# A change to a kernel

A Trainium2 kernel in raw Bass. Each change is traced through the code before it is run; then its result is given, and at the end why.

## The inputs

The reference program's inputs, by name, type and shape:

~~~text
x: float32 [32, 128, 128]
ctx_1024: float32 [32, 77, 128]
mask_1x1xSxS2_ik0: int32 [1, 1, 128, 77]
L0_xattn_W_q: float32 [128, 128]
L0_xattn_b_q: float32 [128]
L0_xattn_W_k: float32 [128, 128]
L0_xattn_b_k: float32 [128]
L0_xattn_W_v: float32 [128, 128]
L0_xattn_b_v: float32 [128]
L0_xattn_W_o: float32 [128, 128]
L0_xattn_b_o: float32 [128]
L0_ffn_Wp: float32 [128, 128]
L0_ffn_sim_matrix: float32 [8, 128]
L0_ffn_temperature: float32 []
L0_ffn_W1: float32 [8, 128, 512]
L0_ffn_b1: float32 [8, 512]
L0_ffn_W2: float32 [8, 512, 128]
L0_ffn_b2: float32 [8, 128]
~~~

## The kernel

This version passes the check below. Parts that the changes do not touch are left out, as marked.

~~~python
import concourse.bass as bass
from concourse import mybir
from contextlib import ExitStack
import math
def xattn_moe_kernel(nc, x, ctx, mask, w_q, b_q, w_k, b_k, w_v, b_v, w_o, b_o,
                     w_p, sim, temp, w1, b1, w2, b2, out):
    f32, bf16, i32, u32 = mybir.dt.float32, mybir.dt.bfloat16, mybir.dt.int32, mybir.dt.uint32
    ALU, ACT, AX = mybir.AluOpType, mybir.ActivationFunctionType, mybir.AxisListType
    NB, S, D = x.shape
    SK = ctx.shape[1]
    NE, _, F = w1.shape
    H = 16
    DH = D // H
    P = 128
    assert S == P and D == P
    NTOK = NB * S
    TOPK = 2
    G = 4
    HG = H // G
    QR = P // G
    HB = 512 // SK
    SCALE = 1.0 / math.sqrt(DH)
    MASKED = -3.0e38
    LN_EPS = 1e-5
    NORM_EPS2 = 1e-24
    FC = F // P
    REGION = NTOK + P
    N_TILES = (NTOK * TOPK + NE * (P - 1)) // P
    SPARE = N_TILES - NTOK * TOPK // P
    ROW = 132
    SKIP = 1 << 20
    RING = 4
    FRING = 8
    N_CONSTS = 15
    AHEAD = 3
    TT = N_TILES + AHEAD
    assert (NE - 1) * FC < 32
    lists = nc.dram_tensor("lists", (NE * REGION + SPARE * P, ROW), f32, kind="Internal").ap()
    results = nc.dram_tensor("results", (TOPK * NTOK, D), f32, kind="Internal").ap()
    est = ExitStack()
    with est:
        def sb(name, shape, dt=f32):
            return est.enter_context(nc.sbuf_tensor(name, shape, dt))
        def sem(name):
            return est.enter_context(nc.semaphore(name))
        identf = sb("identf", [P, P])
# ... lines 47 to 51 left out
        neghalf = sb("neghalf", [P, 1])
        iota_e = sb("iota_e", [P, NE + 1])
        list_base = sb("list_base", [P, NE + 1])
        iota_t = sb("iota_t", [P, TT])
        dests = sb("dests", [P, NB, TOPK], i32)
        fill = sb("fill", [P, ROW])
        wnat = sb("wnat", [P, 5, P])
# ... lines 59 to 106 left out
        mv2 = sb("mv2", [P, 2, 2])
        ve2 = sb("ve2", [P, 2])
        rstd2 = sb("rstd2", [P, 2])
        rows = sb("rows", [P, RING, TOPK, ROW])
# ... lines 111 to 126 left out
        slots = sb("slots", [P, RING, TOPK], i32)
        cnt = sb("cnt", [P, NE])
        cnti = sb("cnti", [P, NE], i32)
        ntil_i = sb("ntil_i", [P, NE], i32)
        ntil = sb("ntil", [P, NE])
        ones8 = sb("ones8", [P, NE])
        cum = sb("cum", [P, NE])
        start9 = sb("start9", [P, NE + 1])
        cmp = sb("cmp", [P, TT, NE + 1])
        texp = sb("texp", [P, TT])
        rbase = sb("rbase", [P, TT])
        tab_w = sb("tab_w", [P, TT], i32)
        bias_at = sb("bias_at", [P, TT])
        tab_b = sb("tab_b", [P, TT], i32)
        tab_r = sb("tab_r", [P, TT], i32)
        tmin = sb("tmin", [P, TT])
        fill_r = sb("fill_r", [P, NE], i32)
        expd = sb("expd", [P, NB])
        den = sb("den", [P, NB])
        p1 = sb("p1", [P, NB])
        p2 = sb("p2", [P, NB])
        xt = sb("xt", [P, FRING, ROW])
# ... lines 149 to 153 left out
        CH = 4
        YRING = 4
        ys = sb("ys", [P, YRING, TOPK, CH, D])
        warm = sb("warm", [P, 1])
        def on_pool(b):
            return b % 8 in (2, 5, 7)
        def summed_before(b, pool):
            return sum(on_pool(n) == pool for n in range(b))
        ps_s = est.enter_context(nc.psum_tensor("ps_s", [P, 3, 512], f32))
        ps_t = est.enter_context(nc.psum_tensor("ps_t", [P, 2, 512], f32))
        ps_a = est.enter_context(nc.psum_tensor("ps_a", [P, 512], f32))
        ps_b = est.enter_context(nc.psum_tensor("ps_b", [P, 512], f32))
        ps_o = est.enter_context(nc.psum_tensor("ps_o", [P, 512], f32))
        l_w, l_sim, l_bqk, l_mask, l_rows, l_w1, l_w2, l_b2 = (
            sem(n) for n in ("l_w", "l_sim", "l_bqk", "l_mask", "l_rows", "l_w1", "l_w2", "l_b2"))
        consts, filled, spare_filled = sem("consts"), sem("filled"), sem("spare_filled")
        wt_done, wt_copied, wpt_copied, simt_copied = (sem(n) for n in ("wt_done", "wt_copied", "wpt_copied", "simt_copied"))
        sim_sqd, sim_inv, sim_dir, simt_done, wgp_done, wgp_copied = (
            sem(n) for n in ("sim_sqd", "sim_inv", "sim_dir", "simt_done", "wgp_done", "wgp_copied"))
# ... lines 173 to 176 left out
        scattered = [sem(f"scattered{r}") for r in range(RING)]
# ... lines 178 to 181 left out
                 "n2_ready rn_ready ginv_ready gv_ready top_ready idx_ready diff_ready ohs_ready sel_ready selsum_ready "
                 "rank_done rk_ready prod_ready slot_ready").split()
        E = {n: sem(n) for n in names}
        cnt_done, ends_ready, tab_step, tab_ready, p_exp, p_step = (
            sem(n) for n in ("cnt_done", "ends_ready", "tab_step", "tab_ready", "p_exp", "p_step"))
        xt_loaded = [sem(f"xt_loaded{r}") for r in range(FRING)]
        returned = [sem(f"returned{r}") for r in range(FRING)]
        fnames = "xtT_done xtT_ready w1c_ready up_done h_ready act_ready down_done eo_ready".split()
        FE = {n: sem(n) for n in fnames}
        y_loaded = [sem(f"y_loaded{r}") for r in range(YRING)]
        sum1, sum2, weighted, pool_sum1, pool_sum2, stored = (
            sem(n) for n in ("sum1", "sum2", "weighted", "pool_sum1", "pool_sum2", "stored"))
        def known(b):
            return isinstance(b, int)
        def after(eng, s, b):
            assert known(b) or b.min_val >= 0
            if not known(b) or b >= 0:
                eng.wait_ge(s, b + 1)
        def settled(eng):
            eng.nop(nofuse=True)
        def after_dma(eng, ring, b, r, n=16):
            assert known(b) or b.min_val >= r
            if not known(b) or b >= 0:
                eng.wait_ge(ring[r], (b - r) * (n // len(ring)) + n)
        def steps(eng, step, first, last, lo, hi, body=RING):
            n = (hi - lo + 1) // body * body
            for i in range(first, lo):
                step(i, i)
            with eng.Fori(lo, lo + n - body + 1, body) as i0:
                for u in range(body):
                    step(i0 + u, lo + u)
            for i in range(lo + n, last + 1):
                step(i, i)
        def has(i, k, n=NB):
            return not known(i) or 0 <= i + k < n
        def at(ap, b):
            return ap[:, b, :] if known(b) else ap[:, bass.ds(b, 1), :].rearrange("p a n -> p (a n)")
        def fill_lists(eng, experts):
            eng.wait_ge(ends_ready, 1)
            for e in experts:
                row = eng.value_load(fill_r[0:1, e:e + 1], min_val=e * REGION, max_val=e * REGION + NTOK)
                eng.dma_start(lists[bass.ds(row, P), :], fill[:, :]).then_inc(spare_filled, 16)
        block = est.enter_context(nc.Block())
        @block.sync
        def _(sp):
            def step(i, m):
                b, r = i, m % RING
                if has(i, 0):
                    after(sp, E["xn_ready"], b - RING)
                    after(sp, E["xb_ready"], b - RING)
                    sp.dma_start(xin[:, r, :], x[b, :, :] if known(b) else x[bass.ds(b, 1), :, :].rearrange("a s d -> (a s) d")
                                 ).then_inc(x_loaded[r], 16)
                    after(sp, E["cT_done"], b - RING)
                    sp.dma_start(cin[0:SK, r, :], ctx[b, :, :] if known(b) else ctx[bass.ds(b, 1), :, :].rearrange("a s d -> (a s) d")
                                 ).then_inc(c_loaded[r], 16)
            step(0, 0)
            sp.dma_start(wnat[:, 1, :], w_k).then_inc(l_w, 16)
            sp.dma_start(wnat[:, 0, :], w_q).then_inc(l_w, 16)
            sp.dma_start(simn[:, :], sim).then_inc(l_sim, 16)
            sp.dma_start(b1n[:, :], b1.rearrange("e (c f) -> (e c) f", f=P)).then_inc(l_sim, 16)
            sp.dma_start(maski[:, :], mask.rearrange("a b q k -> (a b q) k")).then_inc(l_mask, 16)
            for b in range(1, RING):
                step(b, b)
            sp.dma_start(w1s[:, :].rearrange("p (e f) -> p e f", e=NE), w1.rearrange("e d f -> d e f")).then_inc(l_w1, 16)
            sp.dma_start(w2s[:, :].rearrange("p (e c d) -> p e c d", e=NE, c=FC),
                          w2.rearrange("e (c p) d -> p e c d", p=P)).then_inc(l_w2, 16)
            sp.dma_start(b2s[:, :], b2.rearrange("e d -> (e d)").partition_broadcast(P)).then_inc(l_b2, 16)
            steps(sp, step, RING, NB - 1, RING, NB - 1)
            sp.wait_ge(filled, 1)
            for n in range(SPARE):
                sp.dma_start(lists[NE * REGION + n * P:NE * REGION + (n + 1) * P, :], fill[:, :]).then_inc(spare_filled, 16)
            fill_lists(sp, range(0, NE // 2))
            sp.wait_ge(spare_filled, 16 * (SPARE + NE))
            for r in range(RING):
                sp.wait_ge(scattered[r], NB // RING * 16 * TOPK)
            sp.wait_ge(tab_ready, 1)
            def load_tile(j, m):
                r = m % FRING
                after(sp, FE["xtT_done"], j - FRING)
                after_dma(sp, returned, j - FRING, r)
                row = sp.value_load(tab_r[0:1, j:j + 1] if known(j) else tab_r[0:1, bass.ds(j, 1)],
                                    min_val=0, max_val=NE * REGION + (SPARE - 1) * P)
                sp.dma_start(xt[:, r, :], lists[bass.ds(row, P), :]).then_inc(xt_loaded[r], 16)
            steps(sp, load_tile, 0, N_TILES - 1, FRING, N_TILES - 1, FRING)
            for r in range(FRING):
                sp.wait_ge(returned[r], len(range(r, N_TILES, FRING)) * 16)
            res = results.rearrange("(k c t p) d -> c k p t d", k=TOPK, t=CH, p=P)
            def load_results(c):
                for k in range(TOPK):
                    sp.dma_start(ys[:, c % YRING, k, :, :], res[c, k]).then_inc(y_loaded[c % YRING], 16)
            for c in range(YRING):
                load_results(c)
            for c in range(NB // CH):
                sp.wait_ge(sum2, summed_before(CH * (c + 1), False))
                sp.wait_ge(pool_sum2, summed_before(CH * (c + 1), True))
                if c + YRING < NB // CH:
                    load_results(c + YRING)
                sp.dma_start(out[c * CH:(c + 1) * CH, :, :].rearrange("t p d -> p t d"), x2[:, c * CH:(c + 1) * CH, :]
                             ).then_inc(stored, 16)
            sp.wait_ge(stored, 16 * (NB // CH))
        @block.gpsimd
        def _(pool):
            nc.gpsimd.memset(identf[:, :], 0.0).then_inc(consts, 1)
            nc.gpsimd.memset(onesb[:, :], 1.0).then_inc(consts, 1)
            nc.gpsimd.memset(headmask[:, :], 1.0).then_inc(consts, 1)
            nc.gpsimd.memset(neghalf[:, :], -0.5).then_inc(consts, 1)
            nc.gpsimd.memset(fill[:, :], 0.0).then_inc(consts, 1)
            nc.gpsimd.memset(selsum[:, 0, :], 0.0).then_inc(consts, 1)
            pool.wait_ge(consts, 6)
            nc.gpsimd.affine_select(out=identf[:, :], in_=identf[:, :], compare_op=ALU.not_equal, fill=1.0, base=0,
                                    pattern=[[-1, P]], channel_multiplier=1).then_inc(consts, 1)
            nc.gpsimd.affine_select(out=tri[:, :], in_=onesb[:, :], compare_op=ALU.is_gt, fill=0.0, base=0,
                                    pattern=[[1, P]], channel_multiplier=-1).then_inc(consts, 1)
            nc.gpsimd.affine_select(out=headmask[:, :], in_=headmask[:, :], compare_op=ALU.is_ge, fill=0.0, base=0,
                                    pattern=[[-DH, H]], channel_multiplier=1).then_inc(consts, 1)
            pool.wait_ge(consts, 9)
            nc.gpsimd.affine_select(out=headmask[:, :], in_=headmask[:, :], compare_op=ALU.is_ge, fill=0.0, base=DH - 1,
                                    pattern=[[DH, H]], channel_multiplier=-1).then_inc(consts, 1)
            nc.gpsimd.tensor_copy(identb[:, :], identf[:, :]).then_inc(consts, 1)
            nc.gpsimd.iota(iota_e[:, :], [[1, NE + 1]], base=0, channel_multiplier=0,
                           allow_small_or_imprecise_dtypes=True).then_inc(consts, 1)
            nc.gpsimd.iota(list_base[:, :], [[REGION, NE + 1]], base=0, channel_multiplier=0,
                           allow_small_or_imprecise_dtypes=True).then_inc(consts, 1)
            nc.gpsimd.iota(iota_t[:, :], [[1, TT]], base=0, channel_multiplier=0,
                           allow_small_or_imprecise_dtypes=True).then_inc(consts, 1)
            nc.gpsimd.iota(dests[:, :, :], [[P, NB], [NTOK, TOPK]], base=0, channel_multiplier=1).then_inc(consts, 1)
            nc.gpsimd.iota(fill[:, D:D + 1].bitcast(i32), [[1, 1]], base=SKIP, channel_multiplier=0).then_inc(filled, 1)
            pool.wait_ge(consts, N_CONSTS)
            pool.dma_start(bv[:, :], b_v.partition_broadcast(P)).then_inc(l_rows, 16)
            pool.dma_start(bo_row[:, :], b_o.partition_broadcast(P)).then_inc(l_rows, 16)
            pool.dma_start(tempc[:, :], temp.partition_broadcast(P)).then_inc(l_rows, 16)
            pool.wait_ge(sim_sqd, 1)
            nc.gpsimd.tensor_scalar(sim_n2[:, 1:2], sim_n2[:, 0:1], NORM_EPS2, 1.0, ALU.max, ALU.mult).then_inc(sim_inv, 1)
            pool.wait_ge(sim_inv, 1)
            nc.gpsimd.tensor_tensor(sim_n2[:, 2:3], sim_n2[:, 1:2], neghalf[0:NE, :], ALU.pow).then_inc(sim_inv, 1)
            pool.wait_ge(vzero, 4)
            pool.wait_ge(headmask4_ready, 1)
            def step(i, m):
                if has(i, 2):
                    b, r = i + 2, (m + 2) % RING
                    after(pool, E["ln1"], b)
                    settled(pool)
                    nc.gpsimd.tensor_scalar(ve1[:, r:r + 1], mv1[:, r, 1:2], LN_EPS, 1.0, ALU.add, ALU.mult).then_inc(E["var1"], 1)
                    after(pool, E["var1"], b)
                    after(pool, E["xn_ready"], b - RING)
                    nc.gpsimd.tensor_tensor(rstd1[:, r:r + 1], ve1[:, r:r + 1], neghalf[:, :], ALU.pow).then_inc(E["rs1"], 1)
                if has(i, -4):
                    b, r = i - 4, (m - 4) % 2
                    after(pool, E["sq_ready"], b)
                    settled(pool)
                    nc.gpsimd.tensor_scalar(n2c[:, r:r + 1], n2[:, r:r + 1], NORM_EPS2, 1.0, ALU.max, ALU.mult
                                            ).then_inc(E["n2_ready"], 1)
                    after(pool, E["n2_ready"], b)
                    nc.gpsimd.tensor_tensor(rn[:, r:r + 1], n2c[:, r:r + 1], neghalf[:, :], ALU.pow).then_inc(E["rn_ready"], 1)
                    after(pool, E["rn_ready"], b)
                    after(pool, E["gv_ready"], b - 2)
                    nc.gpsimd.tensor_tensor(ginv[:, r:r + 1], rn[:, r:r + 1], invtemp[:, :], ALU.mult
                                            ).then_inc(E["ginv_ready"], 1)
                if has(i, -5):
                    b, r = i - 5, (m - 5) % RING
                    after(pool, E["dest_ready"], b)
                    after(pool, E["xn2_ready"], b)
                    after(pool, E["slot_ready"], b)
                    settled(pool)
                    for k in range(TOPK):
                        nc.gpsimd.indirect_dma_start(lists, bass.IndirectOffsetOnAxis(ap=slots[:, r, k:k + 1], axis=0),
                                                     rows[:, r, k, :], None).then_inc(scattered[r], 16)
                if has(i, -2):
                    b, r = i - 2, (m - 2) % 2
                    after(pool, E["ln2"], b)
                    settled(pool)
                    nc.gpsimd.tensor_scalar(ve2[:, r:r + 1], mv2[:, r, 1:2], LN_EPS, 1.0, ALU.add, ALU.mult).then_inc(E["var2"], 1)
                    after(pool, E["var2"], b)
                    after(pool, E["xn2_ready"], b - 2)
                    nc.gpsimd.tensor_tensor(rstd2[:, r:r + 1], ve2[:, r:r + 1], neghalf[:, :], ALU.pow).then_inc(E["rs2"], 1)
                    r = (m - 2) % RING
                    after_dma(pool, scattered, b - RING, r, 16 * TOPK)
                    settled(pool)
                    d = dests[:, b, :] if known(b) else dests[:, bass.ds(b, 1), :].rearrange("p a n -> p (a n)")
                    nc.gpsimd.tensor_copy(rows[:, r, :, D:D + 1].rearrange("p k o -> p (k o)").bitcast(i32), d
                                          ).then_inc(E["dest_ready"], 1)
                if has(i, 1):
                    b, r = i + 1, (m + 1) % RING
                    after_dma(pool, x_loaded, b, r)
                    nc.gpsimd.tensor_tensor(at(x2, b), xin[:, r, :], bo[:, :], ALU.add).then_inc(E["xb_ready"], 1)
                if has(i, 2):
                    b, r = i + 2, (m + 2) % 2
                    after(pool, E["k_ready"], b)
                    after(pool, E["s1_done"], b - 2)
                    nc.gpsimd.tensor_tensor(kbd[:, r, :, :], kT[:, r, :].unsqueeze(1).to_broadcast([P, HG, SK]),
                                            headmask4[:, :].unsqueeze(2).to_broadcast([P, HG, SK]), ALU.mult
                                            ).then_inc(E["kbd_ready"], 1)
# ... lines 374 to 376 left out
            steps(pool, step, -1, NB + 4, 6, NB - 3)
            def give_back(j, m):
                r = m % FRING
                after(pool, FE["eo_ready"], j)
                settled(pool)
                nc.gpsimd.indirect_dma_start(results, bass.IndirectOffsetOnAxis(ap=xt[:, r, D:D + 1].bitcast(i32), axis=0),
                                             eo[:, r, :], None, bounds_check=TOPK * NTOK - 1, oob_is_err=False
                                             ).then_inc(returned[r], 16)
            steps(pool, give_back, 0, N_TILES - 1, 0, N_TILES - 1, FRING)
            for c in range(NB // CH):
                mine = [b for b in range(c * CH, (c + 1) * CH) if on_pool(b)]
                pool.wait_ge(weighted, TOPK * summed_before(CH * (c + 1), True))
                for b in mine:
                    nc.gpsimd.tensor_tensor(x2[:, b, :], ys[:, c % YRING, 0, b % CH, :], x2[:, b, :], ALU.add).then_inc(pool_sum1, 1)
                for b in mine:
                    pool.wait_ge(pool_sum1, summed_before(b + 1, True))
                    nc.gpsimd.tensor_tensor(x2[:, b, :], ys[:, c % YRING, 1, b % CH, :], x2[:, b, :], ALU.add).then_inc(pool_sum2, 1)
        @block.tensor
        def _(pe):
            pe.wait_ge(l_w, 16 * 5)
            pe.wait_ge(consts, N_CONSTS)
            for n in range(4):
                last = nc.tensor.transpose(ps_t[:, 0, n * P:(n + 1) * P], wnat[:, n, :], identf[:, :])
            last.then_inc(wt_done, 1)
            nc.tensor.transpose(ps_t[:, 1, 0:P], wnat[:, 4, :], identf[:, :])
            pe.wait_ge(l_sim, 16 * 2)
            nc.tensor.transpose(ps_t[:, 1, P:P + NE * FC], b1n[:, :], identf[0:NE * FC, 0:NE * FC]).then_inc(wt_done, 1)
            pe.wait_ge(wt_copied, 1)
            def scores(r, bank, first=True, last=True):
                h0, nh = bank * HB, min(HB, H - bank * HB)
                groups = range(h0 // HG, (h0 + nh - 1) // HG + 1)
# ... lines 408 to 520 left out
            pe.wait_ge(sim_dir, 1)
            nc.tensor.transpose(ps_o[:, 0:NE], simd[:, :], identf[0:NE, 0:NE]).then_inc(simt_done, 1)
            step(-1, -1)
            pe.wait_ge(simt_copied, 1)
            nc.tensor.matmul(ps_o[:, 0:NE], wnat[:, 4, :], simT[:, :], start=True, stop=True).then_inc(wgp_done, 1)
            pe.wait_ge(mask_ready, 1)
            step(0, 0)
# ... lines 528 to 530 left out
            after(pe, E["selsum_ready"], NB - 1)
            after(pe, E["rk_ready"], NB - 1)
            nc.tensor.matmul(ps_b[:, 0:NE], onesb[:, :], selsum[:, NB % 2, :], start=True, stop=True).then_inc(cnt_done, 1)
            pe.wait_ge(l_w2, 16)
            pe.wait_ge(tab_ready, 1)
            ps_x = [ps_a, ps_b]
            ps_e = [ps_o, ps_s[:, 2, :]]
            def tile(j, m):
                if has(j, 2, N_TILES):
                    r, q = m % 2, (m + 2) % FRING
                    after_dma(pe, xt_loaded, j + 2, q)
                    after(pe, FE["xtT_ready"], j)
                    nc.tensor.transpose(ps_x[r][:, 0:P], xt[:, q, 0:D], identf[:, :]).then_inc(FE["xtT_done"], 1)
                if has(j, 1, N_TILES):
                    r = (m + 1) % 2
                    after(pe, FE["xtT_ready"], j + 1)
                    after(pe, FE["w1c_ready"], j + 1)
                    after(pe, FE["h_ready"], j - 1)
                    for c in range(FC):
                        last = nc.tensor.matmul(ps_s[:, r, c * P:(c + 1) * P], w1c[:, r, c * P:(c + 1) * P], xtT[:, r, :],
                                                start=True, stop=True)
                    last.then_inc(FE["up_done"], 1)
                if has(j, -1, N_TILES):
                    r = (m - 1) % 2
                    b = j - 1
                    e = pe.value_load(tab_w[0:1, b:b + 1] if known(b) else tab_w[0:1, bass.ds(b, 1)],
                                      min_val=0, max_val=(NE - 1) * F)
                    after(pe, FE["act_ready"], j - 1)
                    after(pe, FE["eo_ready"], j - 3)
                    for c in range(FC):
                        last = nc.tensor.matmul(ps_e[r][:, 0:D], hT[:, r, c * P:(c + 1) * P], w2s[:, bass.ds(e + c * D, D)],
                                                start=(c == 0), stop=(c == FC - 1))
                    last.then_inc(FE["down_done"], 1)
            steps(pe, tile, -2, N_TILES, 3, N_TILES - 3, FRING)
        @block.scalar
        def _(act):
# ... lines 567 to 581 left out
            def step(i, m):
                r0, r1 = m % 2, (m + 1) % 2
                if has(i, 0):
                    after(act, E["t3_done"], i - 2)
                    after(act, E["rec_ready"], i - 2)
                    after(act, E["max2"], i)
                    for hd in range(2 * HB, H):
                        c = (hd - 2 * HB) * SK
                        last = nc.scalar.activation(pr[:, r0, hd, :], ps_s[:, 2, c:c + SK], ACT.Exp, bias=mx[:, r0, hd:hd + 1],
                                                    accum_out=sums[:, r0, hd:hd + 1])
                    last.then_inc(E["exp2_done"], 1)
                if has(i, 1):
                    after(act, E["xT_done"], i + 1)
                    after(act, E["q_done"], i - 1)
                    nc.scalar.activation(xT[:, r1, :], ps_a[:, 0:P], ACT.Copy).then_inc(E["xT_ready"], 1)
                if has(i, 2):
                    after(act, E["cT_done"], i + 2)
                    after(act, E["v_done"], i)
                    after(act, E["k_done"], i)
                    nc.scalar.activation(cT[:, r0, :], ps_b[:, 0:SK], ACT.Copy).then_inc(E["cT_ready"], 1)
                if has(i, -1):
                    probs_out(i, 0)
                    probs_out(i, 1)
                if has(i, -3):
                    after(act, E["xn2T_done"], i - 3)
                    after(act, E["g_done"], i - 5)
                    nc.scalar.activation(xn2T[:, r1, :], ps_a[:, 0:P], ACT.Copy).then_inc(E["xn2T_ready"], 1)
                if has(i, 2):
                    after(act, E["k_done"], i + 2)
                    after(act, E["kbd_ready"], i)
                    nc.scalar.activation(kT[:, r0, :], ps_b[:, 0:SK], ACT.Identity, bias=bk[:, 0:1]).then_inc(E["k_ready"], 1)
                if has(i, -1):
                    after(act, E["recT_done"], i - 1)
                    after(act, E["cx_ready"], i - 3)
                    nc.scalar.activation(recT[:, r1, :], ps_o[:, P:2 * P], ACT.Copy).then_inc(E["recT_ready"], 1)
                    probs_out(i, 2)
                    probs_out(i, 3)
                if has(i, 1):
                    after(act, E["q_done"], i + 1)
                    after(act, E["s1_done"], i - 1)
                    for g in range(G):
                        rws = slice(g * QR, (g + 1) * QR)
                        last = nc.scalar.activation(qz[rws, r1, g, :], ps_a[rws, 0:P], ACT.Identity, bias=bqs[rws, 0:1], scale=SCALE)
                    last.then_inc(E["q_ready"], 1)
                if has(i, -3):
                    after(act, E["g_done"], i - 3)
                    after(act, E["ginv_ready"], i - 5)
                    after(act, E["sq_ready"], i - 4)
                    nc.scalar.activation(sq_junk[:, :], ps_b[:, 0:D], ACT.Square, accum_out=n2[:, r1:r1 + 1]
                                         ).then_inc(E["sq_ready"], 1)
                    after(act, E["gv_ready"], i - 5)
                    nc.scalar.activation(dots[:, r1, :], ps_b[:, D:D + NE], ACT.Copy).then_inc(E["dots_ready"], 1)
                if has(i, 0):
                    after(act, E["sub1"], i)
                    p = pr[:, r0, 0:2 * HB, :].rearrange("p h k -> p (h k)")
                    nc.scalar.activation(p, p, ACT.Exp).then_inc(E["exp_done"], 1)
# ... lines 638 to 641 left out
            nc.scalar.activation(wg[:, 0:D], ps_t[:, 1, 0:P], ACT.Copy).then_inc(wpt_copied, 1)
            nc.scalar.activation(b1T[:, 0:NE * FC], ps_t[:, 1, P:P + NE * FC], ACT.Copy).then_inc(wpt_copied, 1)
            act.wait_ge(simt_done, 1)
            nc.scalar.activation(simT[:, :], ps_o[:, 0:NE], ACT.Copy).then_inc(simt_copied, 1)
# ... lines 646 to 648 left out
            act.wait_ge(wgp_done, 1)
            nc.scalar.activation(wg[:, D:D + NE], ps_o[:, 0:NE], ACT.Copy).then_inc(wgp_copied, 1)
            steps(act, step, 0, NB + 2, 5, NB - 3)
            act.wait_ge(filled, 1)
            fill_lists(act, range(NE // 2, NE))
            act.wait_ge(E["diff_ready"], NB)
            nc.scalar.activation(expd[:, :], diff[:, :], ACT.Exp).then_inc(p_exp, 1)
            nc.scalar.activation(warm[:, :], neghalf[:, :], ACT.Gelu)
            act.wait_ge(l_w1, 16)
            act.wait_ge(tab_ready, 1)
            def tile(j, m):
                r = m % 2
                if has(j, 2, N_TILES):
                    b = j + 2
                    e = act.value_load(tab_w[0:1, b:b + 1] if known(b) else tab_w[0:1, bass.ds(b, 1)],
                                       min_val=0, max_val=(NE - 1) * F)
                    after(act, FE["up_done"], j)
                    settled(act)
                    nc.scalar.activation(w1c[:, r, :], w1s[:, bass.ds(e, F)], ACT.Copy).then_inc(FE["w1c_ready"], 1)
                if has(j, 0, N_TILES):
                    after(act, FE["h_ready"], j)
                    after(act, FE["down_done"], j - 2)
                    nc.scalar.activation(hT[:, r, :], h[:, r, :], ACT.Gelu).then_inc(FE["act_ready"], 1)
            steps(act, tile, -2, N_TILES - 1, 2, N_TILES - 3, FRING)
            act.wait_ge(p_step, 4)
            for c in range(NB // CH):
                act.wait_ge(y_loaded[c % YRING], (c // YRING + 1) * 16 * TOPK)
                for b in range(c * CH, (c + 1) * CH):
                    if on_pool(b):
# ... lines 678 to 681 left out
        def _(dve):
# ... lines 683 to 692 left out
            def bank(n, nh):
                return ps_s[:, n, 0:nh * SK].rearrange("p (h k) -> p h k", k=SK)
            hs = 2 * HB
            def maximum(i, r, n, hd, nh):
                after(dve, E[f"s{n}_done"], i)
                nc.vector.tensor_reduce(mx[:, r, hd:hd + nh], bank(n, nh), AX.X, ALU.max, negate=True).then_inc(E[f"max{n}"], 1)
# ... lines 699 to 727 left out
                        nc.vector.tensor_reduce(slots[:, r, :], prod[:, :, :], AX.X, ALU.add).then_inc(E["slot_ready"], 1)
# ... lines 729 to 820 left out
            nc.vector.tensor_scalar(negb[:, :, :], maski[:, :].unsqueeze(1).to_broadcast([P, HB, SK]), 0.0, MASKED,
                                    ALU.is_equal, ALU.mult).then_inc(mask_ready, 1)
            nc.vector.tensor_scalar(maskn[:, :], maski[:, :], 0.0, None, ALU.not_equal).then_inc(mask_step, 1)
            dve.wait_ge(mask_step, 1)
            nc.vector.tensor_reduce(anyk[:, 0:1], maskn[:, :], AX.X, ALU.max).then_inc(mask_step, 1)
            dve.wait_ge(mask_step, 2)
            nc.vector.reciprocal(anyk[:, 1:2], anyk[:, 0:1]).then_inc(mask_step, 1)
            dve.wait_ge(mask_step, 3)
            nc.vector.tensor_scalar(anyk[:, 2:3], anyk[:, 1:2], 0.0, None, ALU.mult).then_inc(mask_step, 1)
            dve.wait_ge(mask_step, 4)
            dve.wait_ge(l_rows, 16 * 3)
            nc.vector.reciprocal(invtemp[:, :], tempc[:, :]).then_inc(itemp, 1)
            nc.vector.tensor_scalar(bo[:, :], bo_row[:, :], anyk[:, 2:3], None, ALU.add).then_inc(bo_ready, 1)
            steps(dve, step, -1, NB + 4, 6, NB - 4)
            n_steps = [0]
            def link(ins):
                n_steps[0] += 1
                ins.then_inc(tab_step, 1)
                dve.wait_ge(tab_step, n_steps[0])
            dve.wait_ge(cnt_done, 1)
            link(nc.vector.tensor_copy(cnt[:, :], ps_b[:, 0:NE]))
            nc.vector.tensor_tensor(fill_r[:, :], cnt[:, :], list_base[:, 0:NE], ALU.add).then_inc(ends_ready, 1)
            link(nc.vector.tensor_scalar(cnti[:, :], cnt[:, :], float(P - 1), None, ALU.add))
            link(nc.vector.tensor_scalar(ntil_i[:, :], cnti[:, :], P.bit_length() - 1, None, ALU.arith_shift_right))
            link(nc.vector.tensor_copy(ntil[:, :], ntil_i[:, :]))
            link(nc.vector.tensor_tensor_scan(cum[:, :], ones8[:, :], ntil[:, :], 0.0, ALU.mult, ALU.add))
            link(nc.vector.tensor_tensor(cmp[:, :, 0:NE], iota_t[:, :].unsqueeze(2).to_broadcast([P, TT, NE]),
                                         cum[:, :].unsqueeze(1).to_broadcast([P, TT, NE]), ALU.is_ge))
            link(nc.vector.tensor_reduce(texp[:, :], cmp[:, :, 0:NE], AX.X, ALU.add))
            link(nc.vector.tensor_scalar(tmin[:, :], texp[:, :], float(NE - 1), float(F), ALU.min, ALU.mult))
            link(nc.vector.tensor_copy(tab_w[:, :], tmin[:, :]))
            link(nc.vector.tensor_scalar(bias_at[:, :], tmin[:, :], float(FC) / F, None, ALU.mult))
            link(nc.vector.tensor_copy(tab_b[:, 0:AHEAD], bias_at[:, 0:AHEAD]))
            link(nc.vector.scalar_tensor_tensor(tab_b[:, AHEAD:TT], bias_at[:, 0:TT - AHEAD], 32.0, bias_at[:, AHEAD:TT],
                                                ALU.mult, ALU.add))
            link(nc.vector.tensor_copy(start9[:, 0:1], list_base[:, 0:1]))
            link(nc.vector.scalar_tensor_tensor(start9[:, 1:NE + 1], cum[:, :], -float(P), list_base[:, 1:NE + 1],
                                                ALU.mult, ALU.add))
            link(nc.vector.tensor_tensor(cmp[:, :, :], texp[:, :].unsqueeze(2).to_broadcast([P, TT, NE + 1]),
                                         iota_e[:, :].unsqueeze(1).to_broadcast([P, TT, NE + 1]), ALU.is_equal))
            link(nc.vector.tensor_tensor(cmp[:, :, :], cmp[:, :, :], start9[:, :].unsqueeze(1).to_broadcast([P, TT, NE + 1]),
                                         ALU.mult))
            link(nc.vector.tensor_reduce(rbase[:, :], cmp[:, :, :], AX.X, ALU.add))
            nc.vector.scalar_tensor_tensor(tab_r[:, :], iota_t[:, :], float(P), rbase[:, :], ALU.mult, ALU.add).then_inc(tab_ready, 1)
            dve.wait_ge(E["diff_ready"], NB)
            nc.vector.memset(den[:, :], 1.0).then_inc(p_step, 1)
            dve.wait_ge(p_exp, 1)
            dve.wait_ge(p_step, 1)
            nc.vector.tensor_tensor(den[:, :], den[:, :], expd[:, :], ALU.add).then_inc(p_step, 1)
            dve.wait_ge(p_step, 2)
            nc.vector.reciprocal(p1[:, :], den[:, :]).then_inc(p_step, 1)
            dve.wait_ge(p_step, 3)
            nc.vector.tensor_tensor(p2[:, :], expd[:, :], p1[:, :], ALU.mult).then_inc(p_step, 1)
            dve.wait_ge(tab_ready, 1)
            dve.wait_ge(wpt_copied, 2)
            dve.wait_ge(l_b2, 16)
# ... lines 877 to 894 left out
                    nc.vector.tensor_copy(xtT[:, r, :], ps_x[r][:, 0:P]).then_inc(FE["xtT_ready"], 1)
# ... lines 896 to 915 left out
_INS = ['x', 'ctx_1024', 'mask_1x1xSxS2_ik0', 'L0_xattn_W_q', 'L0_xattn_b_q', 'L0_xattn_W_k', 'L0_xattn_b_k',
        'L0_xattn_W_v', 'L0_xattn_b_v', 'L0_xattn_W_o', 'L0_xattn_b_o', 'L0_ffn_Wp', 'L0_ffn_sim_matrix',
        'L0_ffn_temperature', 'L0_ffn_W1', 'L0_ffn_b1', 'L0_ffn_W2', 'L0_ffn_b2']
_OUTS = [((32, 128, 128), 'float32')]
def kernel(**inputs):
# ... lines 921 to 926 left out
    for name in _INS:
        a = _np.ascontiguousarray(inputs[name])
        arrays[f"in_{name}_dram"] = a
        args.append(nc.dram_tensor(f"in_{name}_dram", a.shape, _mybir.dt.from_np(a.dtype), kind="ExternalInput").ap())
    for i, (shape, dtype) in enumerate(_OUTS):
        dt = _mybir.dt.from_np(_np.dtype(dtype))
        args.append(nc.dram_tensor(f"out_{i}_dram", shape, dt, kind="ExternalOutput").ap())
# ... lines 934 to 938 left out
~~~

## The check

Each version is built for the chip and then run in the instruction-level simulator with its race detector on. The run must end, and the outputs must be finite and agree with the reference within bounds. A version can fail by a data race, a semaphore race, a deadlock, NaN or inf, wrong values, a read of memory that it has not written, or a refusal by the build. The simulator fills memory that was never written with NaN and refuses most reads of bytes that still belong to an earlier tile.

## Change 1, to the kernel above

~~~diff
--- before.py
+++ after.py
@@ -24,9 +24,8 @@
     LN_EPS = 1e-5
     NORM_EPS2 = 1e-24
     FC = F // P
-    REGION = NTOK + P
+    REGION = P + NTOK
     N_TILES = (NTOK * TOPK + NE * (P - 1)) // P
-    SPARE = N_TILES - NTOK * TOPK // P
     ROW = 132
     SKIP = 1 << 20
     RING = 4
@@ -35,7 +34,7 @@
     AHEAD = 3
     TT = N_TILES + AHEAD
     assert (NE - 1) * FC < 32
-    lists = nc.dram_tensor("lists", (NE * REGION + SPARE * P, ROW), f32, kind="Internal").ap()
+    lists = nc.dram_tensor("lists", (NE * REGION, ROW), f32, kind="Internal").ap()
     results = nc.dram_tensor("results", (TOPK * NTOK, D), f32, kind="Internal").ap()
     est = ExitStack()
     with est:
@@ -52,7 +51,7 @@
         neghalf = sb("neghalf", [P, 1])
         iota_e = sb("iota_e", [P, NE + 1])
         list_base = sb("list_base", [P, NE + 1])
-        iota_t = sb("iota_t", [P, TT])
+        iota_p = sb("iota_p", [P, 1])
         dests = sb("dests", [P, NB, TOPK], i32)
         fill = sb("fill", [P, ROW])
         wnat = sb("wnat", [P, 5, P])
@@ -131,16 +130,21 @@
         ntil = sb("ntil", [P, NE])
         ones8 = sb("ones8", [P, NE])
         cum = sb("cum", [P, NE])
-        start9 = sb("start9", [P, NE + 1])
-        cmp = sb("cmp", [P, TT, NE + 1])
-        texp = sb("texp", [P, TT])
-        rbase = sb("rbase", [P, TT])
-        tab_w = sb("tab_w", [P, TT], i32)
-        bias_at = sb("bias_at", [P, TT])
-        tab_b = sb("tab_b", [P, TT], i32)
-        tab_r = sb("tab_r", [P, TT], i32)
-        tmin = sb("tmin", [P, TT])
-        fill_r = sb("fill_r", [P, NE], i32)
+        starts = sb("starts", [P, 2, NE + 1])
+        cmp = sb("cmp", [P, NE])
+        texp = sb("texp", [P, 1])
+        oh_t = sb("oh_t", [P, NE + 1])
+        start_oh = sb("start_oh", [P, 2, NE + 1])
+        start = sb("start", [P, 2])
+        first = sb("first", [P, 1])
+        cols = sb("cols", [P, 2])
+        again = sb("again", [P, P])
+        skip = sb("skip", [P, TT], i32)
+        didx = sb("didx", [P, FRING], i32)
+        tab_w = sb("tab_w", [1, TT], i32)
+        bias_at = sb("bias_at", [1, TT])
+        tab_b = sb("tab_b", [1, TT], i32)
+        tab_r = sb("tab_r", [1, TT], i32)
         expd = sb("expd", [P, NB])
         den = sb("den", [P, NB])
         p1 = sb("p1", [P, NB])
@@ -166,7 +170,7 @@
         ps_o = est.enter_context(nc.psum_tensor("ps_o", [P, 512], f32))
         l_w, l_sim, l_bqk, l_mask, l_rows, l_w1, l_w2, l_b2 = (
             sem(n) for n in ("l_w", "l_sim", "l_bqk", "l_mask", "l_rows", "l_w1", "l_w2", "l_b2"))
-        consts, filled, spare_filled = sem("consts"), sem("filled"), sem("spare_filled")
+        consts, filled, prefilled = sem("consts"), sem("filled"), sem("prefilled")
         wt_done, wt_copied, wpt_copied, simt_copied = (sem(n) for n in ("wt_done", "wt_copied", "wpt_copied", "simt_copied"))
         sim_sqd, sim_inv, sim_dir, simt_done, wgp_done, wgp_copied = (
             sem(n) for n in ("sim_sqd", "sim_inv", "sim_dir", "simt_done", "wgp_done", "wgp_copied"))
@@ -182,11 +186,11 @@
                  "n2_ready rn_ready ginv_ready gv_ready top_ready idx_ready diff_ready ohs_ready sel_ready selsum_ready "
                  "rank_done rk_ready prod_ready slot_ready").split()
         E = {n: sem(n) for n in names}
-        cnt_done, ends_ready, tab_step, tab_ready, p_exp, p_step = (
-            sem(n) for n in ("cnt_done", "ends_ready", "tab_step", "tab_ready", "p_exp", "p_step"))
+        cnt_done, tab_step, cols_ready, cols_T, rows_ready, again_ready, again_T, skip_ready, tab_ready, p_exp, p_step = (
+            sem(n) for n in ("cnt_done", "tab_step", "cols_ready", "cols_T", "rows_ready", "again_ready", "again_T", "skip_ready", "tab_ready", "p_exp", "p_step"))
         xt_loaded = [sem(f"xt_loaded{r}") for r in range(FRING)]
         returned = [sem(f"returned{r}") for r in range(FRING)]
-        fnames = "xtT_done xtT_ready w1c_ready up_done h_ready act_ready down_done eo_ready".split()
+        fnames = "xtT_done xtT_ready didx_ready w1c_ready up_done h_ready act_ready down_done eo_ready".split()
         FE = {n: sem(n) for n in fnames}
         y_loaded = [sem(f"y_loaded{r}") for r in range(YRING)]
         sum1, sum2, weighted, pool_sum1, pool_sum2, stored = (
@@ -216,11 +220,6 @@
             return not known(i) or 0 <= i + k < n
         def at(ap, b):
             return ap[:, b, :] if known(b) else ap[:, bass.ds(b, 1), :].rearrange("p a n -> p (a n)")
-        def fill_lists(eng, experts):
-            eng.wait_ge(ends_ready, 1)
-            for e in experts:
-                row = eng.value_load(fill_r[0:1, e:e + 1], min_val=e * REGION, max_val=e * REGION + NTOK)
-                eng.dma_start(lists[bass.ds(row, P), :], fill[:, :]).then_inc(spare_filled, 16)
         block = est.enter_context(nc.Block())
         @block.sync
         def _(sp):
@@ -246,21 +245,20 @@
             sp.dma_start(w2s[:, :].rearrange("p (e c d) -> p e c d", e=NE, c=FC),
                           w2.rearrange("e (c p) d -> p e c d", p=P)).then_inc(l_w2, 16)
             sp.dma_start(b2s[:, :], b2.rearrange("e d -> (e d)").partition_broadcast(P)).then_inc(l_b2, 16)
+            sp.wait_ge(filled, 1)
+            for e in range(NE):
+                sp.dma_start(lists[e * REGION:e * REGION + P, :], fill[:, :]).then_inc(prefilled, 16)
             steps(sp, step, RING, NB - 1, RING, NB - 1)
-            sp.wait_ge(filled, 1)
-            for n in range(SPARE):
-                sp.dma_start(lists[NE * REGION + n * P:NE * REGION + (n + 1) * P, :], fill[:, :]).then_inc(spare_filled, 16)
-            fill_lists(sp, range(0, NE // 2))
-            sp.wait_ge(spare_filled, 16 * (SPARE + NE))
+            sp.wait_ge(prefilled, 16 * NE)
             for r in range(RING):
                 sp.wait_ge(scattered[r], NB // RING * 16 * TOPK)
-            sp.wait_ge(tab_ready, 1)
+            sp.wait_ge(rows_ready, 1)
             def load_tile(j, m):
                 r = m % FRING
                 after(sp, FE["xtT_done"], j - FRING)
                 after_dma(sp, returned, j - FRING, r)
                 row = sp.value_load(tab_r[0:1, j:j + 1] if known(j) else tab_r[0:1, bass.ds(j, 1)],
-                                    min_val=0, max_val=NE * REGION + (SPARE - 1) * P)
+                                    min_val=0, max_val=NE * REGION - P)
                 sp.dma_start(xt[:, r, :], lists[bass.ds(row, P), :]).then_inc(xt_loaded[r], 16)
             steps(sp, load_tile, 0, N_TILES - 1, FRING, N_TILES - 1, FRING)
             for r in range(FRING):
@@ -300,9 +298,9 @@
             nc.gpsimd.tensor_copy(identb[:, :], identf[:, :]).then_inc(consts, 1)
             nc.gpsimd.iota(iota_e[:, :], [[1, NE + 1]], base=0, channel_multiplier=0,
                            allow_small_or_imprecise_dtypes=True).then_inc(consts, 1)
-            nc.gpsimd.iota(list_base[:, :], [[REGION, NE + 1]], base=0, channel_multiplier=0,
+            nc.gpsimd.iota(list_base[:, :], [[REGION, NE + 1]], base=P, channel_multiplier=0,
                            allow_small_or_imprecise_dtypes=True).then_inc(consts, 1)
-            nc.gpsimd.iota(iota_t[:, :], [[1, TT]], base=0, channel_multiplier=0,
+            nc.gpsimd.iota(iota_p[:, :], [[1, 1]], base=0, channel_multiplier=1,
                            allow_small_or_imprecise_dtypes=True).then_inc(consts, 1)
             nc.gpsimd.iota(dests[:, :, :], [[P, NB], [NTOK, TOPK]], base=0, channel_multiplier=1).then_inc(consts, 1)
             nc.gpsimd.iota(fill[:, D:D + 1].bitcast(i32), [[1, 1]], base=SKIP, channel_multiplier=0).then_inc(filled, 1)
@@ -316,6 +314,30 @@
             nc.gpsimd.tensor_tensor(sim_n2[:, 2:3], sim_n2[:, 1:2], neghalf[0:NE, :], ALU.pow).then_inc(sim_inv, 1)
             pool.wait_ge(vzero, 4)
             pool.wait_ge(headmask4_ready, 1)
+            def scatter(i, m):
+                if has(i, -5):
+                    b, r = i - 5, (m - 5) % RING
+                    after(pool, E["dest_ready"], b)
+                    after(pool, E["xn2_ready"], b)
+                    after(pool, E["slot_ready"], b)
+                    settled(pool)
+                    for k in range(TOPK):
+                        nc.gpsimd.indirect_dma_start(lists, bass.IndirectOffsetOnAxis(ap=slots[:, r, k:k + 1], axis=0),
+                                                     rows[:, r, k, :], None).then_inc(scattered[r], 16)
+            def second_rstd(b, n):
+                r = n % 2
+                after(pool, E["ln2"], b)
+                settled(pool)
+                nc.gpsimd.tensor_scalar(ve2[:, r:r + 1], mv2[:, r, 1:2], LN_EPS, 1.0, ALU.add, ALU.mult).then_inc(E["var2"], 1)
+                after(pool, E["var2"], b)
+                after(pool, E["xn2_ready"], b - 2)
+                nc.gpsimd.tensor_tensor(rstd2[:, r:r + 1], ve2[:, r:r + 1], neghalf[:, :], ALU.pow).then_inc(E["rs2"], 1)
+                r = n % RING
+                after_dma(pool, scattered, b - RING, r, 16 * TOPK)
+                settled(pool)
+                d = dests[:, b, :] if known(b) else dests[:, bass.ds(b, 1), :].rearrange("p a n -> p (a n)")
+                nc.gpsimd.tensor_copy(rows[:, r, :, D:D + 1].rearrange("p k o -> p (k o)").bitcast(i32), d
+                                      ).then_inc(E["dest_ready"], 1)
             def step(i, m):
                 if has(i, 2):
                     b, r = i + 2, (m + 2) % RING
@@ -337,29 +359,13 @@
                     after(pool, E["gv_ready"], b - 2)
                     nc.gpsimd.tensor_tensor(ginv[:, r:r + 1], rn[:, r:r + 1], invtemp[:, :], ALU.mult
                                             ).then_inc(E["ginv_ready"], 1)
-                if has(i, -5):
-                    b, r = i - 5, (m - 5) % RING
-                    after(pool, E["dest_ready"], b)
-                    after(pool, E["xn2_ready"], b)
-                    after(pool, E["slot_ready"], b)
-                    settled(pool)
-                    for k in range(TOPK):
-                        nc.gpsimd.indirect_dma_start(lists, bass.IndirectOffsetOnAxis(ap=slots[:, r, k:k + 1], axis=0),
-                                                     rows[:, r, k, :], None).then_inc(scattered[r], 16)
+                last_tiles = known(i) and i >= NB
+                if not last_tiles:
+                    scatter(i, m)
                 if has(i, -2):
-                    b, r = i - 2, (m - 2) % 2
-                    after(pool, E["ln2"], b)
-                    settled(pool)
-                    nc.gpsimd.tensor_scalar(ve2[:, r:r + 1], mv2[:, r, 1:2], LN_EPS, 1.0, ALU.add, ALU.mult).then_inc(E["var2"], 1)
-                    after(pool, E["var2"], b)
-                    after(pool, E["xn2_ready"], b - 2)
-                    nc.gpsimd.tensor_tensor(rstd2[:, r:r + 1], ve2[:, r:r + 1], neghalf[:, :], ALU.pow).then_inc(E["rs2"], 1)
-                    r = (m - 2) % RING
-                    after_dma(pool, scattered, b - RING, r, 16 * TOPK)
-                    settled(pool)
-                    d = dests[:, b, :] if known(b) else dests[:, bass.ds(b, 1), :].rearrange("p a n -> p (a n)")
-                    nc.gpsimd.tensor_copy(rows[:, r, :, D:D + 1].rearrange("p k o -> p (k o)").bitcast(i32), d
-                                          ).then_inc(E["dest_ready"], 1)
+                    second_rstd(i - 2, m - 2)
+                if last_tiles:
+                    scatter(i, m)
                 if has(i, 1):
                     b, r = i + 1, (m + 1) % RING
                     after_dma(pool, x_loaded, b, r)
@@ -377,12 +383,18 @@
             steps(pool, step, -1, NB + 4, 6, NB - 3)
             def give_back(j, m):
                 r = m % FRING
+                after_dma(pool, xt_loaded, j, r)
+                after_dma(pool, returned, j - FRING, r)
+                nc.gpsimd.tensor_tensor(didx[:, r:r + 1], xt[:, r, D:D + 1].bitcast(i32), skip[:, j:j + 1] if known(j) else
+                                        skip[:, bass.ds(j, 1)], ALU.add).then_inc(FE["didx_ready"], 1)
+                after(pool, FE["didx_ready"], j)
                 after(pool, FE["eo_ready"], j)
                 settled(pool)
-                nc.gpsimd.indirect_dma_start(results, bass.IndirectOffsetOnAxis(ap=xt[:, r, D:D + 1].bitcast(i32), axis=0),
+                nc.gpsimd.indirect_dma_start(results, bass.IndirectOffsetOnAxis(ap=didx[:, r:r + 1], axis=0),
                                              eo[:, r, :], None, bounds_check=TOPK * NTOK - 1, oob_is_err=False
                                              ).then_inc(returned[r], 16)
-            steps(pool, give_back, 0, N_TILES - 1, 0, N_TILES - 1, FRING)
+            pool.wait_ge(skip_ready, 1)
+            steps(pool, give_back, 0, N_TILES - 1, FRING, N_TILES - 1, FRING)
             for c in range(NB // CH):
                 mine = [b for b in range(c * CH, (c + 1) * CH) if on_pool(b)]
                 pool.wait_ge(weighted, TOPK * summed_before(CH * (c + 1), True))
@@ -531,8 +543,14 @@
             after(pe, E["selsum_ready"], NB - 1)
             after(pe, E["rk_ready"], NB - 1)
             nc.tensor.matmul(ps_b[:, 0:NE], onesb[:, :], selsum[:, NB % 2, :], start=True, stop=True).then_inc(cnt_done, 1)
+            pe.wait_ge(cols_ready, 1)
+            nc.tensor.transpose(ps_a[0:1, 0:P], cols[:, 0:1], identf[:, :])
+            nc.tensor.transpose(ps_a[0:1, P:2 * P], cols[:, 1:2], identf[:, :]).then_inc(cols_T, 1)
+            pe.wait_ge(again_ready, 1)
+            nc.tensor.matmul(ps_b[:, 0:TT], again[:, :], identf[:, 0:TT], start=True, stop=True).then_inc(again_T, 1)
             pe.wait_ge(l_w2, 16)
             pe.wait_ge(tab_ready, 1)
+            pe.wait_ge(skip_ready, 1)
             ps_x = [ps_a, ps_b]
             ps_e = [ps_o, ps_s[:, 2, :]]
             def tile(j, m):
@@ -649,8 +667,6 @@
             act.wait_ge(wgp_done, 1)
             nc.scalar.activation(wg[:, D:D + NE], ps_o[:, 0:NE], ACT.Copy).then_inc(wgp_copied, 1)
             steps(act, step, 0, NB + 2, 5, NB - 3)
-            act.wait_ge(filled, 1)
-            fill_lists(act, range(NE // 2, NE))
             act.wait_ge(E["diff_ready"], NB)
             nc.scalar.activation(expd[:, :], diff[:, :], ACT.Exp).then_inc(p_exp, 1)
             nc.scalar.activation(warm[:, :], neghalf[:, :], ACT.Gelu)
@@ -837,31 +853,42 @@
                 n_steps[0] += 1
                 ins.then_inc(tab_step, 1)
                 dve.wait_ge(tab_step, n_steps[0])
+            link(nc.vector.memset(starts[:, 1, NE:NE + 1], 0.0))
             dve.wait_ge(cnt_done, 1)
             link(nc.vector.tensor_copy(cnt[:, :], ps_b[:, 0:NE]))
-            nc.vector.tensor_tensor(fill_r[:, :], cnt[:, :], list_base[:, 0:NE], ALU.add).then_inc(ends_ready, 1)
             link(nc.vector.tensor_scalar(cnti[:, :], cnt[:, :], float(P - 1), None, ALU.add))
             link(nc.vector.tensor_scalar(ntil_i[:, :], cnti[:, :], P.bit_length() - 1, None, ALU.arith_shift_right))
             link(nc.vector.tensor_copy(ntil[:, :], ntil_i[:, :]))
             link(nc.vector.tensor_tensor_scan(cum[:, :], ones8[:, :], ntil[:, :], 0.0, ALU.mult, ALU.add))
-            link(nc.vector.tensor_tensor(cmp[:, :, 0:NE], iota_t[:, :].unsqueeze(2).to_broadcast([P, TT, NE]),
-                                         cum[:, :].unsqueeze(1).to_broadcast([P, TT, NE]), ALU.is_ge))
-            link(nc.vector.tensor_reduce(texp[:, :], cmp[:, :, 0:NE], AX.X, ALU.add))
-            link(nc.vector.tensor_scalar(tmin[:, :], texp[:, :], float(NE - 1), float(F), ALU.min, ALU.mult))
-            link(nc.vector.tensor_copy(tab_w[:, :], tmin[:, :]))
-            link(nc.vector.tensor_scalar(bias_at[:, :], tmin[:, :], float(FC) / F, None, ALU.mult))
+            nc.vector.tensor_copy(starts[:, 0, 0:1], list_base[:, 0:1]).then_inc(tab_step, 1)
+            nc.vector.scalar_tensor_tensor(starts[:, 0, 1:NE + 1], cum[:, :], -float(P), list_base[:, 1:NE + 1],
+                                           ALU.mult, ALU.add).then_inc(tab_step, 1)
+            nc.vector.scalar_tensor_tensor(starts[:, 1, 0:NE], cnt[:, :], -float(P), list_base[:, 0:NE],
+                                           ALU.add, ALU.add).then_inc(tab_step, 1)
+            n_steps[0] += 3
+            link(nc.vector.tensor_scalar(cmp[:, :], cum[:, :], iota_p[:, 0:1], None, ALU.is_le))
+            link(nc.vector.tensor_reduce(texp[:, :], cmp[:, :], AX.X, ALU.add))
+            nc.vector.tensor_scalar(cols[:, 0:1], texp[:, :], float(NE - 1), float(F), ALU.min, ALU.mult).then_inc(tab_step, 1)
+            n_steps[0] += 1
+            link(nc.vector.tensor_scalar(oh_t[:, :], iota_e[:, :], texp[:, 0:1], None, ALU.is_equal))
+            link(nc.vector.tensor_tensor(start_oh[:, :, :], starts[:, :, :], oh_t[:, :].unsqueeze(1).to_broadcast([P, 2, NE + 1]),
+                                         ALU.mult))
+            link(nc.vector.tensor_reduce(start[:, :], start_oh[:, :, :], AX.X, ALU.add))
+            link(nc.vector.scalar_tensor_tensor(first[:, :], iota_p[:, :], float(P), start[:, 0:1], ALU.mult, ALU.add))
+            nc.vector.tensor_tensor(cols[:, 1:2], first[:, :], start[:, 1:2], ALU.min).then_inc(cols_ready, 1)
+            dve.wait_ge(cols_ready, 1)
+            nc.vector.tensor_tensor(again[:, :], first[:, 0:1].to_broadcast([P, P]), cols[:, 1:2].to_broadcast([P, P]), ALU.subtract
+                                    ).then_inc(again_ready, 1)
+            dve.wait_ge(cols_T, 1)
+            nc.vector.tensor_copy(tab_r[:, :], ps_a[0:1, P:P + TT]).then_inc(rows_ready, 1)
+            nc.vector.tensor_copy(tab_w[:, :], ps_a[0:1, 0:TT]).then_inc(tab_step, 1)
+            n_steps[0] += 1
+            link(nc.vector.tensor_scalar(bias_at[:, :], ps_a[0:1, 0:TT], float(FC) / F, None, ALU.mult))
             link(nc.vector.tensor_copy(tab_b[:, 0:AHEAD], bias_at[:, 0:AHEAD]))
-            link(nc.vector.scalar_tensor_tensor(tab_b[:, AHEAD:TT], bias_at[:, 0:TT - AHEAD], 32.0, bias_at[:, AHEAD:TT],
-                                                ALU.mult, ALU.add))
-            link(nc.vector.tensor_copy(start9[:, 0:1], list_base[:, 0:1]))
-            link(nc.vector.scalar_tensor_tensor(start9[:, 1:NE + 1], cum[:, :], -float(P), list_base[:, 1:NE + 1],
-                                                ALU.mult, ALU.add))
-            link(nc.vector.tensor_tensor(cmp[:, :, :], texp[:, :].unsqueeze(2).to_broadcast([P, TT, NE + 1]),
-                                         iota_e[:, :].unsqueeze(1).to_broadcast([P, TT, NE + 1]), ALU.is_equal))
-            link(nc.vector.tensor_tensor(cmp[:, :, :], cmp[:, :, :], start9[:, :].unsqueeze(1).to_broadcast([P, TT, NE + 1]),
-                                         ALU.mult))
-            link(nc.vector.tensor_reduce(rbase[:, :], cmp[:, :, :], AX.X, ALU.add))
-            nc.vector.scalar_tensor_tensor(tab_r[:, :], iota_t[:, :], float(P), rbase[:, :], ALU.mult, ALU.add).then_inc(tab_ready, 1)
+            nc.vector.scalar_tensor_tensor(tab_b[:, AHEAD:TT], bias_at[:, 0:TT - AHEAD], 32.0, bias_at[:, AHEAD:TT],
+                                           ALU.mult, ALU.add).then_inc(tab_ready, 1)
+            dve.wait_ge(again_T, 1)
+            nc.vector.tensor_scalar(skip[:, :], ps_b[:, 0:TT], iota_p[:, 0:1], float(SKIP), ALU.is_gt, ALU.mult).then_inc(skip_ready, 1)
             dve.wait_ge(E["diff_ready"], NB)
             nc.vector.memset(den[:, :], 1.0).then_inc(p_step, 1)
             dve.wait_ge(p_exp, 1)
~~~

### Trace

**Step 1. Hunks in order.**
- `REGION = P + NTOK` has the same value. `SPARE` is gone and `lists` shrinks to `NE * REGION` rows.
- `iota_t` [P,TT] becomes `iota_p` [P,1].
- Table buffers: `starts`, `cmp`, `texp`, `oh_t`, `start_oh`, `start`, `first`, `cols`, `again`, `skip`, `didx` are new or reshaped. `tab_*` and `bias_at` become one partition.
- Semaphores: `spare_filled` and `ends_ready` leave. `prefilled`, `cols_ready`, `cols_T`, `rows_ready`, `again_ready`, `again_T`, `skip_ready`, `didx_ready` arrive.
- `fill_lists` is removed from SP and ACT. SP prefills P rows before each list and waits on `rows_ready`.
- Pool: `list_base` starts at P, the scatter moves after the second rstd for i >= NB, and `give_back` computes `didx`.
- PE: two transposes into `ps_a` and one matmul into `ps_b`.
- DVE: the table chain is rewritten.

**Step 2. Constants.** Does `N_CONSTS = 15` still match? There are 6 memsets, 3 affine_selects, 1 more affine_select, 1 copy, and iotas for `iota_e`, `list_base`, `iota_p`, `dests`: 15. The `fill` iota runs after `pool.wait_ge(consts, 9)`, so its memset has landed, and it increments `filled`. The pool reaches it without any DMA, so SP's earlier `wait_ge(filled, 1)` cannot hang.

**Step 3. Row ranges.** NB=32, NTOK=4096, REGION=4224. Take NE=8: N_TILES=(8192+1016)//128=71 and TT=74. List e has its data from e*4224+128, with at most 4096 rows, ending at (e+1)*4224. The prefill covers e*4224 to e*4224+127, so the two are disjoint. Slots take their base in omitted DVE lines. `list_base` is the only printed list origin, and those lines are not settled here. Prefill DMAs run beside scatters, on other rows. SP waits `prefilled >= 128`, the full count of eight DMAs, and all `scattered` before any load.

**Step 4. Tile starts.** `starts[0,e]` = list_base[e] - 128*cum[e-1], so `first` = list_base[e] + 128*(t - cum[e-1]). `starts[1,e]` = cnt - 128 + list_base[e], the start of the last full window.
- cnt=300, third tile: first=base+256, min=base+172, again=84. Rows 0..83 repeat the second tile, and 84..127 are rows 256..299 of the list.
- cnt=50: first=base, min=base-78, again=78. The 78 leading rows are prefill and 50 are real.
- Exact multiple: again=0, so nothing is skipped.
- Spare tile, texp=8: first is at least 33920, starts[1,8]=0.0, so min=0. It reads rows 0..127, all prefilled, with a large again, so every row is skipped.

The largest row is 7*4224+4096=33664=NE*REGION-P, equal to the new `max_val`. No unwritten row is read.

**Step 5. Initialised bytes and DVE order.** Are all 18 entries of `starts` written? The memset gives [1,8], the copy [0,0], the two fused ops [0,1:9] and [1,0:8]. Three of these only increment `tab_step`, then `n_steps[0] += 3`, and `link(cmp)` waits for them all. `texp` is linked before `cols[:,0:1]` and `oh_t` read it. `oh_t`, `start_oh`, `start` and `first` are linked too. `again` reads column 1 after `dve.wait_ge(cols_ready, 1)`. The skill's warning that DRAIN does not protect a same-engine read after write (VectorE: DVE Perf Modes) is met by these waits.

**Step 6. PE operands.** `cols[:, 0:1]` is [128,1] stationary against `identf`, giving [1,128] fp32 in `ps_a[0:1, 0:P]`. The second fills P:2P. Both fit a 2 KiB bank and neither accumulates. The matmul `again.T @ identf[:, 0:TT]` gives out[m,t]=again(t) for every m, a broadcast over partitions. All of `again` is finite, since partitions past TT compute finite values, so the zero products are harmless.

**Step 7. PSUM ownership.** Can `again` overwrite counts in `ps_b` still unread? The count copy is linked long before `again_ready`. Can the first expert transposes hit `ps_a` while the tables are read? `tab_w` and `bias_at` are covered by the `tab_step` waits before `tab_ready`, and the `tab_r` copy stands ahead of them in DVE's strict FIFO. For `ps_b`, the PE waits `skip_ready`, incremented by its reader. During the again matmul DVE may read `ps_a`, which is another bank. Earlier ACT reads of `ps_a` and `ps_b` feed routing for the last block, which precedes `selsum_ready` and `cnt_done`.

**Step 8. Consumers of tables.** SP reads `tab_r` after `rows_ready`, incremented by its writer. PE and ACT read `tab_w[0:1]` after `tab_ready`, and the tab_w increment is counted (`n_steps[0] += 1`) before the bias link. Omitted DVE code reads `tab_b`; row 0 is still provided. PSUM sources are read by DVE only.

**Step 9. give_back.** j=0: wait xt_loaded[0]>=16, no returned wait. j=8: 8*2+16=32 for xt_loaded, 16 for returned. The loop runs i0=8..56, 56 trips, then 64..70. Does the assert `b.min_val >= r` hold for j-8? The minimum is u, and r=u, which explains the new `lo` of FRING. With the old 0 it would have failed. `didx[:, r]` is rewritten only after `returned` of j-8. The next load of `xt[:, r]` waits `returned` of j, after pool's add, so that WAR closes and no further xt_loaded increment can meet pool's wait. The add is all int32: dest+2^20, or 2^21 at most, past `bounds_check`; 2^21*512 bytes is 2^30, which fits 32 bits. `didx_ready` orders the add before descriptor generation. `skip` is covered by `skip_ready`.

**Step 10. Are results complete?** Each real row is kept in exactly one tile: `ps_b > p` skips p < again only. So no destination is written twice or missed.

**Step 11. Moved scatter.** i=32: second_rstd(30) waits scattered for 26, issued at i=31. i=33: second_rstd(31) waits for 27, ring 3: 24*8+32=224, seven blocks, the last issued at i=32. Could ln2 of 31 need a scatter held behind it? ln2(31) needs at most earlier normalised rows, and xn2(30) needs ring slot 26. DVE's order is partly left out (step), but no printed wait closes a cycle. Inside the Fori, `known(i)` is false and the order is the old one.

**Step 12. Removed waits and resources.** ACT loses `filled` and `ends_ready`, which guarded only its own fills. `cmp` shrinks by about 2.6 KiB per partition while `again` and `skip` add 808 bytes. Net semaphores rise by six.

**Step 13. Forecast.** No fault emerges. The riskiest access is the overlapped window load with its skipped rows, closed by the `starts`/`min` arithmetic, the prefill and `skip_ready`. The remaining doubt is the omitted slot code and any omitted use of a reshaped name. The version is expected to pass.

Verdict before the run: it passes the check (chance of passing: 85 in 100).

### Result

The version passed the check.

## Why change 1 passed

A near version failed with a data race:

~~~text
RaceCondition: Single-core race (core 0)
WRITE(results) without proper synchronization with prior op WRITE(results) that updates returned5 to 16, but this WRITE only waited on returned5 >= 0. Both are SDMA packets (numbered per (queue, engine) ring, over the whole run, in the order their producers registered them): prior is packet #72 on SWDGE queue 0 (qPoolDynamic) engine 2; current is packet #73 on SWDGE queue 0 (qPoolDynamic) engine 0: different SDMA engines of one queue, and nothing but a waited semaphore orders packets across engines. Remedy: wait the earlier DMA's semaphore before issuing the later one, or keep every packet of  [cut]
[cut]
~~~

From that version to this one (the hunks that bear on the fault; 2 others are left out):

~~~diff
--- before.py
+++ after.py
@@ -381,10 +384,16 @@
             def give_back(j, m):
                 r = m % FRING
+                after_dma(pool, xt_loaded, j, r)
+                after_dma(pool, returned, j - FRING, r)
+                nc.gpsimd.tensor_tensor(didx[:, r:r + 1], xt[:, r, D:D + 1].bitcast(i32), skip[:, j:j + 1] if known(j) else
+                                        skip[:, bass.ds(j, 1)], ALU.add).then_inc(FE["didx_ready"], 1)
+                after(pool, FE["didx_ready"], j)
                 after(pool, FE["eo_ready"], j)
                 settled(pool)
-                nc.gpsimd.indirect_dma_start(results, bass.IndirectOffsetOnAxis(ap=xt[:, r, D:D + 1].bitcast(i32), axis=0),
+                nc.gpsimd.indirect_dma_start(results, bass.IndirectOffsetOnAxis(ap=didx[:, r:r + 1], axis=0),
                                              eo[:, r, :], None, bounds_check=TOPK * NTOK - 1, oob_is_err=False
                                              ).then_inc(returned[r], 16)
-            steps(pool, give_back, 0, N_TILES - 1, 0, N_TILES - 1, FRING)
+            pool.wait_ge(skip_ready, 1)
+            steps(pool, give_back, 0, N_TILES - 1, FRING, N_TILES - 1, FRING)
             for c in range(NB // CH):
                 mine = [b for b in range(c * CH, (c + 1) * CH) if on_pool(b)]
@@ -538,6 +547,9 @@
             nc.tensor.transpose(ps_a[0:1, 0:P], cols[:, 0:1], identf[:, :])
             nc.tensor.transpose(ps_a[0:1, P:2 * P], cols[:, 1:2], identf[:, :]).then_inc(cols_T, 1)
+            pe.wait_ge(again_ready, 1)
+            nc.tensor.matmul(ps_b[:, 0:TT], again[:, :], identf[:, 0:TT], start=True, stop=True).then_inc(again_T, 1)
             pe.wait_ge(l_w2, 16)
             pe.wait_ge(tab_ready, 1)
+            pe.wait_ge(skip_ready, 1)
             ps_x = [ps_a, ps_b]
             ps_e = [ps_o, ps_s[:, 2, :]]
@@ -865,4 +877,7 @@
             link(nc.vector.scalar_tensor_tensor(first[:, :], iota_p[:, :], float(P), start[:, 0:1], ALU.mult, ALU.add))
             nc.vector.tensor_tensor(cols[:, 1:2], first[:, :], start[:, 1:2], ALU.min).then_inc(cols_ready, 1)
+            dve.wait_ge(cols_ready, 1)
+            nc.vector.tensor_tensor(again[:, :], first[:, 0:1].to_broadcast([P, P]), cols[:, 1:2].to_broadcast([P, P]), ALU.subtract
+                                    ).then_inc(again_ready, 1)
             dve.wait_ge(cols_T, 1)
             nc.vector.tensor_copy(tab_r[:, :], ps_a[0:1, P:P + TT]).then_inc(rows_ready, 1)
@@ -873,4 +888,6 @@
             nc.vector.scalar_tensor_tensor(tab_b[:, AHEAD:TT], bias_at[:, 0:TT - AHEAD], 32.0, bias_at[:, AHEAD:TT],
                                            ALU.mult, ALU.add).then_inc(tab_ready, 1)
+            dve.wait_ge(again_T, 1)
+            nc.vector.tensor_scalar(skip[:, :], ps_b[:, 0:TT], iota_p[:, 0:1], float(SKIP), ALU.is_gt, ALU.mult).then_inc(skip_ready, 1)
             dve.wait_ge(E["diff_ready"], NB)
             nc.vector.memset(den[:, :], 1.0).then_inc(p_step, 1)
~~~

Overlapping windows are the weak place. `nc.vector.tensor_tensor(cols[:, 1:2], first[:, :], start[:, 1:2], ALU.min)` pulls an expert's last tile back so that it ends at the list's end. With 300 rows, tile three starts at base+172, and rows 172 to 255 were already in tile two. Their destination numbers would go out twice.

`again` holds first minus the clamped start, here 84. `skip` adds `SKIP` wherever `again` exceeds the partition, and `give_back` scatters through `didx`, so those rows exceed `bounds_check=TOPK * NTOK - 1` and are dropped. Each real destination is then named by one tile.

The near version lacked these lines and scattered through `xt[:, r, D:D + 1].bitcast(i32)`. Its message reports two writes of `results`, the prior one tracked by `returned5` and the later waiting only on `returned5 >= 0`, on different SDMA engines. The likely pair is a clamped last tile and the tile before it; the message names no tiles. The deciding rule is in the message and a skill page: sharing a queue does not order DMA writes on different engines, and a waited semaphore does. The version before the change had no overlap: its tiles started at consecutive multiples of 128 in a list, with filler after the end. Whether the double write would harm a chip is not run.

The trace in hindsight. Steps 4 and 10 decided it: the clamp repeats rows, and `again` removes exactly those, so no destination has two writers. Step 9 is false in "i0=8..56, 56 trips": `Fori(8, 57, 8)` makes 7 trips of 8 steps, 56 steps in all, with 64 to 70 after it. Its semaphore values 16, 32 and 16 recount correctly, as do 33664, 33920, 224, 808 bytes and six net semaphores. NE=8 is printed: `NE, _, F = w1.shape`, and `L0_ffn_W1` is [8, 128, 512]. Steps 3, 7, 8 and 11 lean partly on left-out slot, routing, `tab_b` and `step` lines. The pass settles for the simulator the doubts over slot code, reshaped names and the moved scatter.

To carry over. When fixed-size windows over a list are clamped so that they overlap, check that rows repeated in two windows have only one scatter that writes them back, or that a waited semaphore separates the scatters.
